# A change to a kernel

A Trainium2 kernel in raw Bass. Each change is traced through the code before it is run; then its result is given, and at the end why.

## The inputs

From the reference program:

~~~python
kernel_name = 'mk_vit_tower_d1_tok_img1024_r4_3ddd13'
~~~

The reference program's inputs, by name, type and shape:

~~~text
x: float32 [16, 3, 256, 256]
L0_tok_scharr: float32 [2, 1, 3, 3]
L0_attn_gamma: float32 [256]
L0_attn_beta: float32 [256]
L0_attn_LR: float32 [64]
L0_attn_LI: float32 [64]
L0_attn_CR: float32 [256, 64]
L0_attn_CI: float32 [256, 64]
L0_attn_D: float32 [256]
L0_ffn_w_gate: float32 [1024, 256]
L0_ffn_w_up: float32 [1024, 256]
L0_ffn_w_down: float32 [256, 1024]
~~~

## The kernel

This version passes the check below. Parts that the changes do not touch are left out, as marked.

~~~python
import math
from contextlib import ExitStack
from itertools import islice
import concourse.bass as bass
import numpy as np
from concourse import mybir
def build_vit_block(nc, x, scharr, gamma, beta, lam_re, lam_im, c_re, c_im, d_skip, w_gate, w_up, w_down, out):
    fp32, fp16, bf16, i32 = mybir.dt.float32, mybir.dt.float16, mybir.dt.bfloat16, mybir.dt.int32
    ALU, ACT, AX = mybir.AluOpType, mybir.ActivationFunctionType, mybir.AxisListType
    B, CH, L, H = x.shape
    P = 128
    S2 = L // P
    N = lam_re.shape[0]
    INNER = w_gate.shape[0]
    KC = H // P
    IC = INNER // P
    HI = INNER // 2
    assert 2 * N == P and S2 == 2 and KC == 2 and CH == 3
    GRAY = (0.2989, 0.587, 0.114)
    EPS = 1e-5
    CLIP = 1e-5
    QMAX = 127.0
    MAGIC = 1.5 * 2.0 ** 23
    HMAGIC = 1536.0
    XS = 256.0
    BS = 64.0
    ZS = 1024.0
    KS = 4096.0
# ... lines 29 to 34 stand in the diff
    NT = B * S2
    GT = 8
    LAG = 4
    PIECES = (4, 4, 4, 5, 5, 4, 3, 0)
    PRE = 4
    FINE = 16
# ... lines 41 to 43 left out
    TWO_PI = 2 * math.pi
    PI_A = 6.28125
    PI_B = round((TWO_PI - PI_A) * 2 ** 20) / 2 ** 20
    PI_C = float(np.float32(TWO_PI - PI_A - PI_B))
    PI_32 = float(np.nextafter(np.float32(math.pi), np.float32(0)))
    filters = nc.dram_tensor("filters", (H, P + L, 2), fp16, kind="Internal").ap()
    seam_rows = nc.dram_tensor("seam_rows", (S2, B, H), fp32, kind="Internal").ap()
    ctx = ExitStack()
    with ctx:
        def sb(name, shape, dt):
            return ctx.enter_context(nc.sbuf_tensor(name, shape, dt))
        def sem(name):
            return ctx.enter_context(nc.semaphore(name))
        psum = ctx.enter_context(nc.psum_tensor("psum", [P, 8, 512], fp32))
        bank = [psum[:, i, :] for i in range(8)]
        h = sb("h", [P, NT, H], fp32)
        zhi = sb("zhi", [P, NT, H], fp16)
        zlo = sb("zlo", [P, NT, H], fp16)
        wgT = sb("wgT", [P, KC, INNER], bf16)
        wuT = sb("wuT", [P, KC, INNER], bf16)
        wdT = sb("wdT", [P, IC, H], bf16)
        toe = sb("toe", [P, TS, CG, P, 2], fp16)
# ... lines 66 to 85 stand in the diff
        ones = sb("ones", [P, L], fp32)
        flip = sb("flip", [P, P], fp16)
        shift = sb("shift", [P, 3, P], fp32)
        taps = sb("taps", [P, 18], fp32)
        band = sb("band", [P, 6, P], fp32)
        bparts = sb("bparts", [P, 2, 6, P], fp16)
        wsum = sb("wsum", [P, 3], fp32)
        wmean = sb("wmean", [P, 3], fp32)
        winv = sb("winv", [P, 3], fp32)
        wq = sb("wq", [P, 3], fp32)
        sm = sb("sm", [P, 36], fp32)
        smi = sb("smi", [P, 2], i32)
        F = sb("F", [P, 14, 2 * FINE], fp32)
        FI = sb("FI", [P, 2 * FINE], i32)
        work = toe[:, :, :, :, :].rearrange("p q c l e -> p (q c l e)").bitcast(fp32)
# ... lines 101 to 107 stand in the diff
        ccT = sb("ccT", [P, H], fp32)
        ccTb = sb("ccTb", [P, H], fp32)
        gd = sb("gd", [P, 3, KC], fp32)
# ... lines 111 to 113 left out
        bias = sb("bias", [P, S2, H], fp32)
        ksc = sb("ksc", [P, 6], fp32)
        st = sb("st", [P, 8, 6], fp32)
        mv = sb("mv", [P, 8], fp32)
        nr = sb("nr", [P, 3, 8], fp32)
# ... lines 119 to 125 left out
        gsc = sb("gsc", [P, 3, NT], fp32)
        ptm = sb("ptm", [P, 4, 4], fp32)
# ... lines 128 to 134 stand in the diff
        s_fill = sem("s_fill")
        s_sel = sem("s_sel")
        s_c = sem("s_c")
# ... lines 138 to 144 stand in the diff
        s_tern = sem("s_tern")
        s_wT = sem("s_wT")
        s_wTs = sem("s_wTs")
        s_angle = sem("s_angle")
        s_sin = sem("s_sin")
        s_ccT = sem("s_ccT")
        s_ccTs = sem("s_ccTs")
        s_norm2 = sem("s_norm2")
        s_inv2 = sem("s_inv2")
        s_modes = sem("s_modes")
# ... lines 155 to 160 left out
        s_kpair = sem("s_kpair")
        s_kd = sem("s_kd")
        s_bias = sem("s_bias")
        s_red = sem("s_red")
        s_gray = sem("s_gray")
        s_g1 = sem("s_g1")
        s_ghi = sem("s_ghi")
        s_glo = sem("s_glo")
        s_edge = sem("s_edge")
        s_abs = sem("s_abs")
# ... lines 171 to 173 left out
        s_z = sem("s_z")
        s_zhi = sem("s_zhi")
        s_zlo = sem("s_zlo")
        s_flip = sem("s_flip")
        s_fhi = sem("s_fhi")
        s_flo = sem("s_flo")
        s_hb = sem("s_hb")
# ... lines 181 to 203 left out
        s_pTs = sem("s_pTs")
        s_y = sem("s_y")
# ... lines 206 to 211 stand in the diff
                self.eng, self.s, self.per, self.rnd, self.n = eng, s, per_round, rnd, 0
            def step(self, ins):
                self.n += 1
                ins.then_inc(self.s, 1)
# ... lines 216 to 229 left out
        def rsqrt_steps(v, y, yi, t):
            yield nc.vector.tensor_scalar(yi, v.bitcast(i32), -0.5, 1597463007.0, ALU.mult, ALU.add)
            src = yi.bitcast(fp32)
            for _ in range(3):
                yield nc.vector.tensor_tensor(t, src, src, op=ALU.mult)
# ... lines 235 to 246 stand in the diff
                eng.dma_start(seam_x[B * r:B * r + B, :, :],
                              x[:, :, P - 2 + r:P + 1 + r, :].rearrange("b c y w -> b c (y w)")).then_inc(s_seamx, 16)
            for half in (0, N):
                eng.dma_start(sm[half:half + N, 0:1], lam_re.rearrange("(n a) -> n a", a=1)).then_inc(s_small, 16)
                eng.dma_start(sm[half:half + N, 1:2], lam_im.rearrange("(n a) -> n a", a=1)).then_inc(s_small, 16)
            eng.dma_start(cc[:, :, 0, :], c_re.rearrange("(k p) n -> p k n", p=P)).then_inc(s_small, 16)
            eng.dma_start(cc[:, :, 1, :], c_im.rearrange("(k p) n -> p k n", p=P)).then_inc(s_small, 16)
# ... lines 254 to 259 left out
        def _(sp):
            view = x.rearrange("(k b) c (s p) w -> k s p (b c) w", b=2, s=S2)
            weights = (w_gate, w_up, w_down)
            def load_unit(u):
                if u >= UG:
                    sp.wait_ge(s_gray, u - UG + 1)
# ... lines 266 to 287 stand in the diff
                    sp.wait_ge(s_seam, 1)
                    sp.dma_start(seam_rows.rearrange("s b w -> (s b) w"), he[:, 0, :]).then_inc(s_seamd, 16)
# ... lines 290 to 304 stand in the diff
                    load_toeplitz(TS * r, q, 0)
            with sp.Fori(0, NG // TS) as r:
                for q in range(TS):
                    sp.wait_ge(s_conv, NG + TS * (r - 1) + q + 1)
# ... lines 309 to 315 left out
        def _(pool):
# ... lines 317 to 334 left out
            link = Chain(pool, s_p, 0, 0).step
            def ts(dst, src, a, b, op0, op1=ALU.bypass):
# ... lines 337 to 363 stand in the diff
                ts(k, k, MAGIC, None, ALU.subtract)
                ts(t, k, -LN2_HI, None, ALU.mult)
                tt(r, src, t, ALU.add)
# ... lines 367 to 378 stand in the diff
                for part in parts:
                    ts(t, k, -part, None, ALU.mult)
                    tt(r, r, t, ALU.add)
            pos, arg, kk, rr, tmp, mag, th, an0, an1, cosine, sine, er, ei, ft = (F[:, i, :] for i in range(14))
# ... lines 383 to 480 stand in the diff
                n = GT * r + i
                if r >= 2:
                    pool.wait_ge(s_xq, n - 2 * GT + 2)
                mean = fmv[:, i:i + 2].rearrange("p (i w) -> p i w", w=1).broadcast_to((P, 2, H))
                pool.tensor_tensor(cen_slots(r, i, 2), h[:, n:n + 2, :], mean, op=ALU.subtract).then_inc(s_cen, 1)
# ... lines 486 to 505 left out
        @block.scalar
        def _(act):
# ... lines 508 to 523 stand in the diff
                    act.wait_ge(s_h, u - 1)
# ... lines 525 to 575 stand in the diff
                    act.wait_ge(s_xsc, r + c // GT + 1)
                if from_start(r, c, 2):
                    act.wait_ge(s_xT, n - 1)
                nc.scalar.activation(xq[:, c % 2:c % 2 + 1, :], cen_slots(r + c // GT, c % GT, 1), ACT.Copy, bias=HMAGIC,
                                     scale=xsc[:, bass.ds(n, 1)]).then_inc(s_xq, 1)
# ... lines 581 to 631 left out
        def _(pe):
            T = nc.tensor
            def edges(u):
                if u == 0:
                    pe.wait_ge(s_band, 1)
                pe.wait_ge(s_glo, u + 1)
                if u >= 2:
                    pe.wait_ge(s_abs, u - 1)
                for o in range(2):
# ... lines 641 to 660 stand in the diff
                for k in range(KC):
# ... lines 662 to 686 stand in the diff
            def largest_tap():
                pe.wait_ge(s_kmax, 1)
# ... lines 689 to 710 stand in the diff
                    pe.wait_ge(s_cadd, free)
                for c in range(CG):
                    o = bank[bank_no][:, c * t_count:(c + 1) * t_count]
                    ch = bass.ds((g + q) * CG + c, 1)
                    zh = zhi[:, 0:t_count, ch].rearrange("p t o -> p (t o)")
                    zl = zlo[:, 0:t_count, ch].rearrange("p t o -> p (t o)")
                    T.matmul(o, toe[:, slot, c, :, 0], zh, start=True, stop=False)
                    T.matmul(o, toe[:, slot, c, :, 0], zl, start=False, stop=False)
                    last = T.matmul(o, toe[:, slot, c, :, 1], zh, start=False, stop=True)
# ... lines 720 to 733 stand in the diff
                n = GT * r + c
# ... lines 735 to 790 left out
        def _(dve):
            V = nc.vector
# ... lines 793 to 795 left out
            for dy in range(3):
                for o in range(2):
                    for dx in range(3):
                        m = band[:, 3 * o + dx, :]
                        tap = taps[:, 9 * o + 3 * dy + dx:9 * o + 3 * dy + dx + 1]
                        if dy == 0:
                            ins = V.tensor_scalar(m, shift[:, 0, :], tap, None, ALU.mult)
                        else:
                            ins = V.scalar_tensor_tensor(out=m, in0=shift[:, dy, :], scalar=tap, in1=m, op0=ALU.mult, op1=ALU.add)
# ... lines 805 to 825 stand in the diff
                link(V.tensor_copy(ccT[:, :], bank[7][:, 0:H]))
                V.tensor_tensor(ccTb[:, :], ccT[:, :], beta_b[:, :], op=ALU.mult).then_inc(s_ccTs, 1)
                link(V.tensor_tensor(d_b[:, :], d_b[:, :], beta_b[:, :], op=ALU.mult))
                link(V.tensor_tensor(gd[:, 2, :], gd[:, 0, :], gd[:, 1, :], op=ALU.mult))
            def inverse_norm():
                dve.wait_ge(s_norm2, 1)
# ... lines 832 to 857 left out
            def filter_parts():
# ... lines 859 to 865 left out
                link(V.tensor_scalar(kf[:, :, :], kf[:, :, :], ksc[:, 3:4], None, ALU.mult))
                link(V.tensor_copy(kpair[:, :, P:, 0], kf[:, :, :]))
# ... lines 868 to 880 stand in the diff
            def token_scales(g):
                dve.wait_ge(s_st, 2 * (g + 1))
                ch = Chain(dve, s_nr, 14, g)
                v, y, t = (nr[:, i, :] for i in range(3))
                for ins in moment_steps(st, mv[:, :], v, t, (1.0 + EPS) / ZS ** 2, (EPS / ZS) ** 2):
                    ch.step(ins)
                for ins in rsqrt_steps(v, y, nri[:, :], t):
# ... lines 888 to 936 stand in the diff
                V.scalar_tensor_tensor(out=dst, in0=bank[bank_no][:, 0:CG * tiles].rearrange("p (c t) -> p t c", c=CG),
# ... lines 938 to 947 stand in the diff
                dve.wait_ge(s_fst, GT * (r + 1))
                ch = Chain(dve, s_mom, 4, r)
# ... lines 950 to 1050 left out
    for i, (shape, dtype) in enumerate(_OUTS):
# ... lines 1052 to 1057 left out
~~~

## The check

Each version is built for the chip and then run in the instruction-level simulator with its race detector on. The run must end, and the outputs must be finite and agree with the reference within bounds. A version can fail by a data race, a semaphore race, a deadlock, NaN or inf, wrong values, a read of memory that it has not written, or a refusal by the build. The simulator fills memory that was never written with NaN and refuses most reads of bytes that still belong to an earlier tile.

## Change 1, to the kernel above

~~~diff
--- before.py
+++ after.py
@@ -29,6 +29,7 @@
     UG = 4
     NU = B // 2 * S2
     NUG = NU // UG
+    GS, PS = 4, 3
     CG = 16
     NG = H // CG
     TS = 4
@@ -66,20 +67,24 @@
         img = sb("img", [P, UG * 2 * CH * H], fp32)
         img_u = img[:, :].rearrange("p (q b c w) -> p q b c w", q=UG, b=2, c=CH)
         cen = img[:, 0:2 * GT * H].rearrange("p (i w) -> p i w", w=H)
-        raw = sb("raw", [P, IC * H], fp32)
-        gate = raw[:, :].rearrange("p (a n) -> p a n", a=2)
-        gray = sb("gray", [P, 2, 2, H], fp32)
-        gparts = sb("gparts", [P, 2, 2, 2, H + 2], fp16)
+        raw0 = sb("raw0", [P, IC * H], fp32)
+        gate = raw0[:, :].rearrange("p (a n) -> p a n", a=2)
+        WN = IC * H
+        raw = (raw0[:, :], img[:, 0:WN], img[:, WN:2 * WN])
+        mixed = sb("mixed", [P, GS * 2 * H], fp32)
+        gray = mixed[:, :].rearrange("p (u b w) -> p u b w", u=GS, b=2)
+        gparts = sb("gparts", [P, PS, 2, 2, H + 2], fp16)
         maps = sb("maps", [P, 2, 2, 2, H], fp32)
         z32 = sb("z32", [P, 2, UG, H], fp32)
         znat = sb("znat", [P, 2, 2, UG, H], fp16)
         prod = z32[:, :, :, :].rearrange("p s b w -> p (s b w)").rearrange("p (a n) -> p a n", a=2)
         pq = sb("pq", [P, 2, INNER], fp16)
-        tern = pq[:, :, :].rearrange("p a n -> p (a n)").bitcast(bf16)
-        pT = sb("pT", [P, 2, IC, P], bf16)
-        xq = sb("xq", [P, 2, H], fp16)
-        xT = sb("xT", [P, 2, KC, P], bf16)
-        ysb = sb("ysb", [P, 2, H], fp32)
+        tern = (pq[:, :, :].rearrange("p a n -> p (a n)").bitcast(bf16),
+                img[:, 2 * WN:5 * WN // 2].bitcast(bf16), img[:, 5 * WN // 2:3 * WN].bitcast(bf16))
+        pT = mixed[:, 0:INNER].bitcast(bf16).rearrange("p (a o t) -> p a o t", a=2, o=IC)
+        ysb = mixed[:, INNER:INNER + 2 * H].rearrange("p (a n) -> p a n", a=2)
+        xq = mixed[:, INNER + 2 * H:INNER + 3 * H].bitcast(fp16).rearrange("p (a n) -> p a n", a=2)
+        xT = mixed[:, INNER + 3 * H:INNER + 4 * H].bitcast(bf16).rearrange("p (a k t) -> p a k t", a=2, k=KC)
         ident32 = sb("ident32", [P, P], fp32)
         ident16 = sb("ident16", [P, P], fp16)
         identb = sb("identb", [P, P], bf16)
@@ -101,7 +106,6 @@
         basis, basis_sum, basis_tmp = (work[:, i * L:(i + 1) * L] for i in range(3))
         ge = work[0:2 * B, 18 * L:18 * L + 3 * (H + 2)].rearrange("p (y w) -> p y w", y=3)
         he = work[0:2 * B, 22 * L:24 * L].rearrange("p (o w) -> p o w", o=2)
-        unused = work[:, 32 * L - INNER * KC:]
         seam_x = work[0:2 * B, 8 * L:8 * L + CH * 3 * H].rearrange("p (c w) -> p c w", c=CH)
         kf = work[:, 3 * L:(3 + KC) * L].rearrange("p (k l) -> p k l", l=L)
         cc = sb("cc", [P, KC, 2, N], fp32)
@@ -128,7 +132,6 @@
         ysc = sb("ysc", [P, GT], fp32)
         s_small = sem("s_small")
         s_taps = sem("s_taps")
-        s_he = sem("s_he")
         s_seamx = sem("s_seamx")
         s_raw = sem("s_raw")
         s_img = [sem(f"s_img{q}") for q in range(UG)]
@@ -138,7 +141,7 @@
         s_p = sem("s_p")
         s_seam = sem("s_seam")
         s_seamd = sem("s_seamd")
-        s_patch = sem("s_patch")
+        s_patch = [sem(f"s_patch{g}") for g in range(NUG)]
         s_band = sem("s_band")
         s_wsum = sem("s_wsum")
         s_wtot = sem("s_wtot")
@@ -206,6 +209,7 @@
         s_out = sem("s_out")
         s_store = sem("s_store")
         NSMALL = 12
+        TAIL = NU + 10
         block = ctx.enter_context(nc.Block())
         class Chain:
             def __init__(self, eng, s, per_round, rnd):
@@ -235,12 +239,13 @@
                 yield nc.vector.scalar_tensor_tensor(out=t, in0=t, scalar=-0.5, in1=v, op0=ALU.mult, op1=ALU.mult)
                 yield nc.vector.scalar_tensor_tensor(out=y, in0=t, scalar=1.5, in1=src, op0=ALU.add, op1=ALU.mult)
                 src = y
-        def turned_at(g, j):
-            return B * (j % 2) + 4 * g + 2 * (j // 2)
+        def pair_at(m):
+            g, j = divmod(m, UG)
+            return g, j % 2, 2 * (j // 2), B * (j % 2) + UG * g + 2 * (j // 2)
         def cen_slots(r, i, count):
             return cen[:, bass.ds((r % 2) * GT + i, count), :]
         def conv_bank(g):
-            return 6 + g % 2 if g < NG + PRE else 7
+            return 4 + g % 4 if g < NG + PRE else 7
         def load_small(eng):
             eng.dma_start(taps[:, :], scharr.rearrange("o i y x -> i (o y x)").broadcast_to((P, 18))).then_inc(s_taps, 16)
             for r in range(2):
@@ -266,22 +271,21 @@
                 sp.dma_start(img_u[:, u % UG].rearrange("p b c w -> p (b c) w"), view[u // 2, u % 2]).then_inc(s_img[u % UG], 16)
             def load_weights(i):
                 if i:
-                    sp.wait_ge(s_tern, i)
-                dst = raw[:, :].rearrange("p (o n) -> p o n", n=weights[i].shape[1])
+                    sp.wait_ge(s_gray, NU)
+                dst = raw[i].rearrange("p (o n) -> p o n", n=weights[i].shape[1])
                 sp.dma_start(dst, weights[i].rearrange("(o p) n -> p o n", p=P)).then_inc(s_raw, 16)
             def patch(g):
                 sp.wait_ge(s_h, UG * (g + 1))
                 for s in range(S2):
                     row = (P - 1) * (1 - s)
                     sp.dma_start(h[row:row + 1, B * s + 4 * g:B * s + 4 * g + 4, :],
-                                 seam_rows[s:s + 1, 4 * g:4 * g + 4, :]).then_inc(s_patch, 16)
+                                 seam_rows[s:s + 1, 4 * g:4 * g + 4, :]).then_inc(s_patch[g], 16)
             def load_toeplitz(g, q, off):
                 rows = filters[bass.ds((g + q) * CG, CG), off + 1:off + 2, 0:1]
                 src = bass.AP(rows.tensor, rows.offset, [[2, P], [2 * (P + L), CG], [1, 2 * P]])
                 sp.dma_start(toe[:, q].rearrange("p c l e -> p c (l e)"), src).then_inc(s_toe[q], 16)
             for u in range(UG):
                 load_unit(u)
-            load_weights(0)
             for u in range(UG, NU):
                 load_unit(u)
                 if u == 6:
@@ -290,15 +294,17 @@
                     sp.wait_ge(s_seamd, 16)
                 if u % UG == UG - 1:
                     patch(u // UG - 1)
-                if u in (6, 9):
-                    load_weights(u // 3 - 1)
+                if u == 8:
+                    load_weights(0)
+            for i in (1, 2):
+                load_weights(i)
+            patch(NUG - 1)
             sp.wait_ge(s_kpair, 1)
             sp.dma_start(filters.rearrange("(k p) l c -> p k (l c)", p=P),
                          kpair[:, :, :, :].rearrange("p k l c -> p k (l c)")).then_inc(s_kd, 16)
             sp.wait_ge(s_kd, 16)
             for q in range(TS):
                 load_toeplitz(0, q, 0)
-            patch(NUG - 1)
             with sp.Fori(1, NG // TS) as r:
                 for q in range(TS):
                     sp.wait_ge(s_conv, TS * (r - 1) + q + 1)
@@ -337,27 +343,6 @@
                 link(pool.tensor_scalar(dst, src, a, b, op0=op0, op1=op1))
             def tt(dst, p, q, op):
                 link(pool.tensor_tensor(dst, p, q, op=op))
-            def seam(part):
-                gx = ge[:, :, 1:H + 1]
-                sx = seam_x.rearrange("p c (y w) -> p c y w", w=H)
-                tmp = pT[0:2 * B].rearrange("p a o t -> p (a o t)").bitcast(fp32)
-                if part == 0:
-                    pool.wait_ge(s_taps, 16)
-                    pool.wait_ge(s_seamx, 32)
-                    pool.wait_ge(s_fill, 11)
-                    ts(gx, sx[:, 0], GRAY[0], None, ALU.mult)
-                    for c in (1, 2):
-                        t = tmp[:, 0:3 * H].rearrange("p (y w) -> p y w", w=H)
-                        ts(t, sx[:, c], GRAY[c], None, ALU.mult)
-                        tt(gx, gx, t, ALU.add)
-                    return
-                for i in range(3 * part - 3, 3 * part):
-                    src = ge[:, i // 3, i % 3:i % 3 + H]
-                    dst = he[:, :, :] if i == 0 else tmp[:, 0:2 * H].rearrange("p (o w) -> p o w", w=H)
-                    for o in range(2):
-                        ts(dst[:, o, :], src, taps[0:2 * B, 9 * o + i:9 * o + i + 1], None, ALU.mult)
-                    if i:
-                        tt(he[:, :, :], he[:, :, :], dst, ALU.add)
             def exponential(dst, src, k, r, t, ki):
                 ts(src, src, -87.0, 88.0, ALU.max, ALU.min)
                 ts(k, src, 1.0 / math.log(2.0), MAGIC, ALU.mult, ALU.add)
@@ -367,12 +352,16 @@
                 ts(t, k, -LN2_LO, None, ALU.mult)
                 tt(r, r, t, ALU.add)
                 ts(dst, r, EXP_C[8], None, ALU.mult)
+                yield
                 for i in range(7, 0, -1):
                     ts(dst, dst, EXP_C[i], None, ALU.add)
                     tt(dst, dst, r, ALU.mult)
+                    if i == 4:
+                        yield
                 ts(dst, dst, 1.0, None, ALU.add)
                 ts(ki, k, 127.0, 8388608.0, ALU.add, ALU.mult)
                 tt(dst, dst, ki.bitcast(fp32), ALU.mult)
+                yield
             def turn(r, k, t, parts):
                 ts(k, r, 1.0 / TWO_PI, MAGIC, ALU.mult, ALU.add)
                 ts(k, k, MAGIC, None, ALU.subtract)
@@ -383,98 +372,88 @@
             decay, freq = sm[:, 2:3], sm[:, 3:4]
             cph, sph = sm[:, 10:11], sm[:, 11:12]
             t1, t2, co, si, xr, xi, dn, gr, gi, hr, hi, inv = (sm[:, 12 + i:13 + i] for i in range(12))
-            def modes(part):
-                if part == 0:
-                    pool.wait_ge(s_small, 16 * NSMALL)
-                    exponential(sm[:, 2:4], sm[:, 0:2], sm[:, 4:6], sm[:, 6:8], sm[:, 8:10], smi[:, :])
-                    link(pool.tensor_copy(pos, FI[:, :]))
-                    ts(arg, pos, decay, -1.0, ALU.mult, ALU.mult)
-                elif part == 1:
-                    exponential(mag, arg, kk, rr, tmp, FI[:, :])
-                elif part == 2:
-                    ts(th, pos, freq, None, ALU.mult)
-                    turn(th, kk, tmp, (PI_A, PI_B, PI_C))
-                    for i, ang in enumerate((an0, an1)):
-                        ts(ang, th, (1 - i) * math.pi / 2, None, ALU.add)
-                        turn(ang, kk, tmp, (PI_A, PI_B + PI_C))
-                        pool.tensor_scalar(ang, ang, PI_32, -PI_32, op0=ALU.min, op1=ALU.max).then_inc(s_angle, 1)
-                    for lo, quarter in ((0, 0), (N, 1)):
-                        link(pool.memset(sm[lo:lo + N, 10:11], 1.0 - quarter))
-                        link(pool.memset(sm[lo:lo + N, 11:12], float(quarter)))
-                    tt(t1, freq, freq, ALU.mult)
-                    tt(t2, decay, decay, ALU.mult)
-                    pool.tensor_tensor(dn, t1, t2, op=ALU.add).then_inc(s_norm2, 1)
-                else:
-                    pool.wait_ge(s_sin, 2)
-                    tt(er, mag, cosine, ALU.mult)
-                    tt(ei, mag, sine, ALU.mult)
-                    ts(xr, er[:, 1:2], -1.0, None, ALU.add)
-                    xi = ei[:, 1:2]
-                    tt(t1, decay, xr, ALU.mult)
-                    tt(t2, freq, xi, ALU.mult)
-                    tt(gr, t2, t1, ALU.subtract)
-                    tt(t1, freq, xr, ALU.mult)
-                    tt(t2, decay, xi, ALU.mult)
-                    tt(gi, t1, t2, ALU.add)
-                    pool.wait_ge(s_inv2, 1)
-                    tt(gr, gr, inv, ALU.mult)
-                    ts(gi, gi, inv, -1.0, ALU.mult, ALU.mult)
-                    tt(t1, gi, sph, ALU.mult)
-                    tt(t2, gr, cph, ALU.mult)
-                    tt(hr, t2, t1, ALU.subtract)
-                    tt(t1, gi, cph, ALU.mult)
-                    tt(t2, gr, sph, ALU.mult)
-                    tt(hi, t1, t2, ALU.add)
-                    cr, ci = er[:, FINE:], ei[:, FINE:]
-                    ta, tb = tmp[:, 0:FINE], tmp[:, FINE:]
-                    ts(ta, cr, hr, None, ALU.mult)
-                    ts(tb, ci, hi, None, ALU.mult)
-                    tt(ft[:, 0:FINE], ta, tb, ALU.subtract)
-                    ts(ta, ci, hr, None, ALU.mult)
-                    ts(tb, cr, hi, None, ALU.mult)
-                    pool.tensor_tensor(ft[:, FINE:], ta, tb, op=ALU.add)\
-                        .then_inc(s_modes, 1)
-            def low_gray(u):
-                pool.wait_ge(s_ghi, u + 1)
-                if u == 0:
-                    pool.wait_ge(s_fill, 6)
-                s = u % 2
-                pool.tensor_tensor(gparts[:, s, 1, :, 1:H + 1], gray[:, s], gparts[:, s, 0, :, 1:H + 1], op=ALU.subtract).then_inc(s_glo, 1)
+            def modes():
+                pool.wait_ge(s_small, 16 * NSMALL)
+                yield from exponential(sm[:, 2:4], sm[:, 0:2], sm[:, 4:6], sm[:, 6:8], sm[:, 8:10], smi[:, :])
+                link(pool.tensor_copy(pos, FI[:, :]))
+                tt(t1, freq, freq, ALU.mult)
+                tt(t2, decay, decay, ALU.mult)
+                pool.tensor_tensor(dn, t1, t2, op=ALU.add).then_inc(s_norm2, 1)
+                ts(th, pos, freq, None, ALU.mult)
+                turn(th, kk, tmp, (PI_A, PI_B, PI_C))
+                yield
+                for i, ang in enumerate((an0, an1)):
+                    ts(ang, th, (1 - i) * math.pi / 2, None, ALU.add)
+                    turn(ang, kk, tmp, (PI_A, PI_B + PI_C))
+                    pool.tensor_scalar(ang, ang, PI_32, -PI_32, op0=ALU.min, op1=ALU.max).then_inc(s_angle, 1)
+                    yield
+                ts(arg, pos, decay, -1.0, ALU.mult, ALU.mult)
+                yield from exponential(mag, arg, kk, rr, tmp, FI[:, :])
+                for lo, quarter in ((0, 0), (N, 1)):
+                    link(pool.memset(sm[lo:lo + N, 10:11], 1.0 - quarter))
+                    link(pool.memset(sm[lo:lo + N, 11:12], float(quarter)))
+                yield
+                pool.wait_ge(s_sin, 2)
+                tt(er, mag, cosine, ALU.mult)
+                tt(ei, mag, sine, ALU.mult)
+                ts(xr, er[:, 1:2], -1.0, None, ALU.add)
+                xi = ei[:, 1:2]
+                tt(t1, decay, xr, ALU.mult)
+                tt(t2, freq, xi, ALU.mult)
+                tt(gr, t2, t1, ALU.subtract)
+                tt(t1, freq, xr, ALU.mult)
+                tt(t2, decay, xi, ALU.mult)
+                tt(gi, t1, t2, ALU.add)
+                yield
+                pool.wait_ge(s_inv2, 1)
+                tt(gr, gr, inv, ALU.mult)
+                ts(gi, gi, inv, -1.0, ALU.mult, ALU.mult)
+                tt(t1, gi, sph, ALU.mult)
+                tt(t2, gr, cph, ALU.mult)
+                tt(hr, t2, t1, ALU.subtract)
+                tt(t1, gi, cph, ALU.mult)
+                tt(t2, gr, sph, ALU.mult)
+                tt(hi, t1, t2, ALU.add)
+                yield
+                cr, ci = er[:, FINE:], ei[:, FINE:]
+                ta, tb = tmp[:, 0:FINE], tmp[:, FINE:]
+                ts(ta, cr, hr, None, ALU.mult)
+                ts(tb, ci, hi, None, ALU.mult)
+                tt(ft[:, 0:FINE], ta, tb, ALU.subtract)
+                ts(ta, ci, hr, None, ALU.mult)
+                ts(tb, cr, hi, None, ALU.mult)
+                pool.tensor_tensor(ft[:, FINE:], ta, tb, op=ALU.add).then_inc(s_modes, 1)
+                yield
             def edge_sum(u):
                 pool.wait_ge(s_abs, u + 1)
                 t = B * (u % 2) + 2 * (u // 2)
                 pool.tensor_tensor(h[:, t:t + 2, :], maps[:, u % 2, 0], maps[:, u % 2, 1], op=ALU.add).then_inc(s_h, 1)
             def low_parts(g):
-                pool.wait_ge(s_zhi, g + 1)
-                if g:
-                    pool.wait_ge(s_flip, 4 * g)
-                pool.tensor_tensor(znat[:, 1], z32[:, :, :, :], znat[:, 0], op=ALU.subtract).then_inc(s_zlo, 1)
-            def add_bias(g):
-                pool.wait_ge(s_z, g + 1)
-                if g == 0:
-                    pool.wait_ge(s_bias, 1)
+                for m in range(UG * g, UG * g + UG):
+                    pool.wait_ge(s_zhi, m + 1)
+                    if m >= UG:
+                        pool.wait_ge(s_flip, m - UG + 1)
+                    _, s, q, _ = pair_at(m)
+                    pool.tensor_tensor(znat[:, 1, s, q:q + 2, :], z32[:, s, q:q + 2, :], znat[:, 0, s, q:q + 2, :],
+                                       op=ALU.subtract).then_inc(s_zlo, 1)
+            powers = modes()
+            for _ in islice(powers, 3):
+                pass
+            for k in range(NU + 2):
+                if 1 <= k <= NU:
+                    edge_sum(k - 1)
+                if k < NU:
+                    next(powers, None)
+                g, c = divmod(k - 9, UG)
+                if 0 <= g < NUG - 1 and c == 0:
+                    low_parts(g)
+            pool.wait_ge(s_z, UG * NUG)
+            pool.wait_ge(s_bias, 1)
+            with pool.Fori(0, NG) as r:
+                ch = bass.ds(CG * r, CG)
                 for s in range(S2):
-                    t = slice(B * s + 4 * g, B * s + 4 * g + 4)
-                    pool.tensor_tensor(h[:, t, :], h[:, t, :], bias[:, s:s + 1, :].broadcast_to((P, 4, H)), op=ALU.add).then_inc(s_hb, 1)
-            seam(0)
-            for u in range(NU + 1):
-                if u < NU:
-                    low_gray(u)
-                if 1 <= u <= NU:
-                    edge_sum(u - 1)
-                if 1 <= u <= 3:
-                    seam(u)
-                if u == 3:
-                    pool.tensor_scalar(he[:, :, :], he[:, :, :], 0.5, None, op0=ALU.mult).then_inc(s_he, 1)
-                if 4 <= u <= 7:
-                    modes(u - 4)
-                if u >= 8 and u % UG == 0:
-                    low_parts(u // UG - 2)
-                if u >= 12 and u % UG == 1:
-                    add_bias(u // UG - 3)
-            low_parts(NUG - 1)
-            for g in (NUG - 3, NUG - 2, NUG - 1):
-                add_bias(g)
+                    t = slice(B * s, B * s + B)
+                    pool.tensor_tensor(h[:, t, ch], h[:, t, ch], bias[:, s:s + 1, ch].broadcast_to((P, B, CG)), op=ALU.add).then_inc(s_hb, 1)
             def centre(r, i):
                 if i == 0:
                     pool.wait_ge(s_mom, 4 * (r + 1))
@@ -508,16 +487,16 @@
             load_small(act)
             def red(u):
                 act.wait_ge(s_img[u % UG], 16 * (u // UG + 1))
-                if u >= 2:
-                    act.wait_ge(s_glo, u - 1)
-                nc.scalar.activation(gray[:, u % 2], img_u[:, u % UG, :, 0, :], ACT.Copy, scale=GRAY[0] * XS).then_inc(s_red, 1)
+                if u >= GS:
+                    act.wait_ge(s_glo, u - GS + 1)
+                nc.scalar.activation(gray[:, u % GS], img_u[:, u % UG, :, 0, :], ACT.Copy, scale=GRAY[0] * XS).then_inc(s_red, 1)
             def high_gray(u):
                 act.wait_ge(s_gray, u + 1)
                 if u == 0:
                     act.wait_ge(s_fill, 6)
-                if u >= 2:
-                    act.wait_ge(s_edge, u - 1)
-                nc.scalar.activation(gparts[:, u % 2, 0, :, 1:H + 1], gray[:, u % 2], ACT.Copy).then_inc(s_ghi, 1)
+                if u >= PS:
+                    act.wait_ge(s_edge, u - PS + 1)
+                nc.scalar.activation(gparts[:, u % PS, 0, :, 1:H + 1], gray[:, u % GS], ACT.Copy).then_inc(s_ghi, 1)
             def magnitudes(u):
                 act.wait_ge(s_edge, u + 1)
                 if u >= 2:
@@ -525,51 +504,59 @@
                 nc.scalar.activation(maps[:, u % 2].rearrange("p o b w -> p o (b w)"), psum[:, 2 * (u % 2):2 * (u % 2) + 2, :],
                                      ACT.Abs, scale=1.0 / (XS * BS)).then_inc(s_abs, 1)
             def high_parts(g):
-                act.wait_ge(s_z, g + 1)
-                if g:
-                    act.wait_ge(s_flip, 4 * g)
-                nc.scalar.activation(znat[:, 0], z32[:, :, :, :], ACT.Copy).then_inc(s_zhi, 1)
-            def high_turned(g):
-                for j in range(4):
-                    act.wait_ge(s_flip, 4 * g + j + 1)
-                    t = turned_at(g, j)
-                    nc.scalar.activation(zhi[:, t:t + 2, :], bank[4].rearrange("p (b w) -> p b w", b=2), ACT.Copy).then_inc(s_fhi, 1)
+                for m in range(UG * g, UG * g + UG):
+                    act.wait_ge(s_z, m + 1)
+                    if m >= UG:
+                        act.wait_ge(s_flip, m - UG + 1)
+                    _, s, q, _ = pair_at(m)
+                    nc.scalar.activation(znat[:, 0, s, q:q + 2, :], z32[:, s, q:q + 2, :], ACT.Copy).then_inc(s_zhi, 1)
+            def high_turned(m):
+                act.wait_ge(s_flip, m + 1)
+                t = pair_at(m)[3]
+                nc.scalar.activation(zhi[:, t:t + 2, :], bank[4 + 2 * (m % 2)].rearrange("p (b w) -> p b w", b=2), ACT.Copy).then_inc(s_fhi, 1)
             def weight_sum(i):
                 act.wait_ge(s_raw, 16 * (i + 1))
-                nc.scalar.activation(unused, raw[:, :], ACT.Abs,
-                                     accum_out=wsum[:, i:i + 1]).then_inc(s_wsum, 2)
+                if i == 0:
+                    act.wait_ge(s_abs, NU)
+                else:
+                    act.wait_ge(s_wsum, i)
+                nc.scalar.activation(psum[:, 0:4, :].rearrange("p j n -> p (j n)"), raw[i], ACT.Abs,
+                                     accum_out=wsum[:, i:i + 1]).then_inc(s_wsum, 1)
             def weight_back(i):
                 for k in range(KC):
                     act.wait_ge(s_wT, KC * i + k + 1)
-                    src = bank[6].bitcast(bf16)
+                    src = bank[k % 2].bitcast(bf16)
                     if i < 2:
                         nc.scalar.activation((wgT, wuT)[i][:, k, :], src, ACT.Copy).then_inc(s_wTs, 1)
                     else:
                         nc.scalar.activation(wdT[:, :, k * P:(k + 1) * P], src.rearrange("p (o n) -> p o n", n=P),
                                              ACT.Copy).then_inc(s_wTs, 1)
             red(0)
-            for u in range(NU + 1):
-                if u + 1 < NU:
-                    red(u + 1)
-                if u < NU:
-                    high_gray(u)
-                if u >= 1:
-                    magnitudes(u - 1)
-                if u in (1, 5, 8):
-                    weight_sum({1: 0, 5: 1, 8: 2}[u])
-                if u in (4, 7, 11):
-                    weight_back({4: 0, 7: 1, 11: 2}[u])
-                if u == 7:
+            red(1)
+            high_gray(0)
+            for k in range(TAIL):
+                if k + 2 < NU:
+                    red(k + 2)
+                if k + 1 < NU:
+                    high_gray(k + 1)
+                if 1 <= k <= NU:
+                    magnitudes(k - 1)
+                if k == 5:
                     for i in range(2):
                         act.wait_ge(s_angle, i + 1)
                         nc.scalar.activation(F[:, 9 + i, :], F[:, 7 + i, :], ACT.Sin).then_inc(s_sin, 1)
-                if u >= 8 and u % UG == 0:
-                    high_parts(u // UG - 2)
-                if u >= 9 and u % UG == 1:
-                    high_turned(u // UG - 2)
-            high_turned(NUG - 2)
-            high_parts(NUG - 1)
-            high_turned(NUG - 1)
+                if k == NU:
+                    for i in range(3):
+                        weight_sum(i)
+                g, c = divmod(k - 9, UG)
+                if 0 <= g < NUG and c == 0:
+                    high_parts(g)
+                g, c = divmod(k - 11, UG)
+                if 0 <= g < NUG and c < 2:
+                    high_turned(UG * g + 2 * c)
+                    high_turned(UG * g + 2 * c + 1)
+            for i in range(3):
+                weight_back(i)
             def x_quantize(r, c):
                 n = GT * r + c
                 if c % GT == 0:
@@ -641,20 +628,21 @@
                     dst = bank[2 * (u % 2) + o]
                     for dx in range(3):
                         for i, (bp, gp) in enumerate(((0, 0), (0, 1), (1, 0))):
-                            last = T.matmul(dst, bparts[:, bp, 3 * o + dx, :], gparts[:, u % 2, gp, :, dx:dx + H],
+                            last = T.matmul(dst, bparts[:, bp, 3 * o + dx, :], gparts[:, u % PS, gp, :, dx:dx + H],
                                             start=(dx + i == 0), stop=(dx + i == 4))
                 last.then_inc(s_edge, 1)
-            def turn_round(g):
-                pe.wait_ge(s_zlo, g + 1)
-                if g == 0:
+            def turn_round(m):
+                pe.wait_ge(s_zlo, m + 1)
+                if m == 0:
                     pe.wait_ge(s_sel, 7)
-                for j in range(4):
-                    if 4 * g + j:
-                        pe.wait_ge(s_fhi, 4 * g + j)
-                        pe.wait_ge(s_flo, 4 * g + j)
-                    q = 2 * (j // 2)
-                    T.matmul(bank[4], flip[:, :], znat[:, 0, j % 2, q:q + 2, :], start=True, stop=True)
-                    T.matmul(bank[5], flip[:, :], znat[:, 1, j % 2, q:q + 2, :], start=True, stop=True).then_inc(s_flip, 1)
+                if m == UG:
+                    pe.wait_ge(s_kpair, 1)
+                if m >= 2:
+                    pe.wait_ge(s_fhi, m - 1)
+                    pe.wait_ge(s_flo, m - 1)
+                _, s, q, _ = pair_at(m)
+                T.matmul(bank[4 + 2 * (m % 2)], flip[:, :], znat[:, 0, s, q:q + 2, :], start=True, stop=True)
+                T.matmul(bank[5 + 2 * (m % 2)], flip[:, :], znat[:, 1, s, q:q + 2, :], start=True, stop=True).then_inc(s_flip, 1)
             def modes_transposed():
                 pe.wait_ge(s_small, 16 * NSMALL)
                 pe.wait_ge(s_sel, 7)
@@ -662,25 +650,23 @@
                     last = T.transpose(bank[7][:, k * P:(k + 1) * P], cc[:, k].rearrange("p a n -> p (a n)"), ident32[:, :])
                 last.then_inc(s_ccT, 1)
             def weight_total(i):
-                pe.wait_ge(s_wsum, 2 * i + 2)
-                if i == 0:
-                    pe.wait_ge(s_ccTs, 1)
-                T.matmul(bank[7][:, i:i + 1], ones[:, 0:P], wsum[:, i:i + 1], start=True, stop=True).then_inc(s_wtot, 1)
+                pe.wait_ge(s_wsum, 3)
+                T.matmul(bank[i][:, 0:1], ones[:, 0:P], wsum[:, i:i + 1], start=True, stop=True).then_inc(s_wtot, 1)
             def weight_transposed(i):
                 pe.wait_ge(s_tern, i + 1)
                 for k in range(KC):
-                    if KC * i + k:
-                        pe.wait_ge(s_wTs, KC * i + k)
+                    if KC * i + k >= 2:
+                        pe.wait_ge(s_wTs, KC * i + k - 1)
                     for o in range(IC):
                         at = o * H + k * P if i < 2 else k * INNER + o * P
-                        last = T.transpose(bank[6][:, 64 * o:64 * o + 64].bitcast(bf16), tern[:, at:at + P], identb[:, :])
+                        last = T.transpose(bank[k % 2][:, 64 * o:64 * o + 64].bitcast(bf16), tern[i][:, at:at + P], identb[:, :])
                     last.then_inc(s_wT, 1)
             def filter_products():
                 pe.wait_ge(s_basis, 1)
-                pe.wait_ge(s_tern, 3)
+                pe.wait_ge(s_fhi, UG)
+                pe.wait_ge(s_flo, UG)
                 for k in range(KC):
                     T.matmul(bank[7][:, k * L:(k + 1) * L], ccT[:, k * P:(k + 1) * P], basis, start=True, stop=True)
-                pe.wait_ge(s_wTs, 3 * KC)
                 for s in range(S2):
                     last = T.matmul(bank[6][:, s * H:(s + 1) * H], basis_sum[:, s * P:(s + 1) * P], ccTb[:, :], start=True, stop=True)
                 last.then_inc(s_K, 1)
@@ -689,22 +675,22 @@
                 T.transpose(bank[7][0:1, 0:P], ksc[:, 0:1], ident32[:, :]).then_inc(s_kmT, 1)
                 pe.wait_ge(s_krow, 1)
                 T.matmul(bank[7][:, 256:257], ones[0:1, 0:P], ksc[0:1, 1:2], start=True, stop=True).then_inc(s_kbc, 1)
-            for u in range(NU):
-                edges(u)
-                if u == 2:
+            for k in range(TAIL):
+                if k < NU:
+                    edges(k)
+                if k == 2:
                     modes_transposed()
-                if u in (3, 6, 9):
-                    weight_total(u // 3 - 1)
-                if u in (4, 7, 10):
-                    weight_transposed(u // 3 - 1)
-                if u == 11:
+                if k == 12:
                     filter_products()
-                if u == 12:
+                if k == 13:
                     largest_tap()
-                if u >= 9 and u % UG == 1:
-                    turn_round(u // UG - 2)
-            turn_round(NUG - 2)
-            turn_round(NUG - 1)
+                g, c = divmod(k - 10, UG)
+                if 0 <= g < NUG and c < 2:
+                    turn_round(UG * g + 2 * c)
+                    turn_round(UG * g + 2 * c + 1)
+                if k == NU:
+                    for i in range(3):
+                        weight_total(i)
             def convolve(g, q, slot, t_count, rnd, bank_no, free):
                 pe.wait_ge(s_toe[slot], 16 * (rnd + 1))
                 if free is not None:
@@ -720,14 +706,16 @@
                 last.then_inc(s_conv, 1)
             def convolve_far(i):
                 g = NG + i
-                convolve(i, 0, i % TS, B, g // TS, conv_bank(g), g - 1 if g < NG + PRE else g)
-            pe.wait_ge(s_fhi, 4 * NUG)
-            pe.wait_ge(s_flo, 4 * NUG)
+                convolve(i, 0, i % TS, B, g // TS, conv_bank(g), g - 3 if g < NG + PRE else g)
+            pe.wait_ge(s_fhi, UG * NUG)
+            pe.wait_ge(s_flo, UG * NUG)
             for q in range(TS):
-                convolve(0, q, q, NT, 0, 6 + q % 2, q - 1 if q >= 2 else None)
+                convolve(0, q, q, NT, 0, conv_bank(q), None)
             with pe.Fori(1, NG // TS) as r:
                 for q in range(TS):
-                    convolve(TS * r, q, q, NT, r, 6 + q % 2, TS * r + q - 1)
+                    convolve(TS * r, q, q, NT, r, conv_bank(q), TS * r + q - 3)
+            for i in range(3):
+                weight_transposed(i)
             for i in range(PRE):
                 convolve_far(i)
             def x_transpose(r, c):
@@ -805,21 +793,36 @@
                 link(ins)
             link(V.tensor_copy(bparts[:, 0], band[:, :, :]))
             V.tensor_tensor(bparts[:, 1], band[:, :, :], bparts[:, 0], op=ALU.subtract).then_inc(s_band, 1)
+            def seam_gray():
+                dve.wait_ge(s_seamx, 32)
+                dve.wait_ge(s_fill, 11)
+                gx = ge[:, :, 1:H + 1]
+                sx = seam_x.rearrange("p c (y w) -> p c y w", w=H)
+                link(V.tensor_scalar(gx, sx[:, 0], GRAY[0] / 2, None, ALU.mult))
+                for c in (1, 2):
+                    link(V.scalar_tensor_tensor(out=gx, in0=sx[:, c], scalar=GRAY[c] / 2, in1=gx, op0=ALU.mult, op1=ALU.add))
+            def seam_taps(y):
+                for dx in range(3):
+                    for o in range(2):
+                        tap = taps[0:2 * B, 9 * o + 3 * y + dx:9 * o + 3 * y + dx + 1]
+                        if y == dx == 0:
+                            ins = V.tensor_scalar(he[:, o, :], ge[:, 0, 0:H], tap, None, ALU.mult)
+                        else:
+                            ins = V.scalar_tensor_tensor(out=he[:, o, :], in0=ge[:, y, dx:dx + H], scalar=tap, in1=he[:, o, :],
+                                                         op0=ALU.mult, op1=ALU.add)
+                    link(ins)
             def seam_sum():
-                dve.wait_ge(s_he, 1)
                 link(V.scalar_tensor_tensor(out=he[:, :, :], in0=he[:, :, :], scalar=-1.0, in1=he[:, :, :], op0=ALU.mult, op1=ALU.max))
                 V.tensor_tensor(he[:, 0, :], he[:, 0, :], he[:, 1, :], op=ALU.add).then_inc(s_seam, 1)
             def ternary(i):
                 dve.wait_ge(s_wtot, i + 1)
                 c = slice(i, i + 1)
-                link(V.tensor_scalar(wmean[:, c], bank[7][:, c], 1.0 / (INNER * H), CLIP, ALU.mult, ALU.max))
+                link(V.tensor_scalar(wmean[:, c], bank[i][:, 0:1], 1.0 / (INNER * H), CLIP, ALU.mult, ALU.max))
                 link(V.reciprocal(winv[:, c], wmean[:, c]))
                 link(V.tensor_scalar(wq[:, c], wmean[:, c], 1.0 / QMAX, None, ALU.mult))
-                link(V.tensor_scalar(raw[:, :], raw[:, :], winv[:, c], -1.0, ALU.mult, ALU.max))
-                link(V.tensor_scalar(raw[:, :], raw[:, :], 1.0, MAGIC, ALU.min, ALU.add))
-                if i:
-                    dve.wait_ge(s_wT, KC * i)
-                V.tensor_scalar(tern, raw[:, :], MAGIC, None, ALU.subtract).then_inc(s_tern, 1)
+                link(V.tensor_scalar(raw[i], raw[i], winv[:, c], -1.0, ALU.mult, ALU.max))
+                link(V.tensor_scalar(raw[i], raw[i], 1.0, MAGIC, ALU.min, ALU.add))
+                V.tensor_scalar(tern[i], raw[i], MAGIC, None, ALU.subtract).then_inc(s_tern, 1)
             def mode_matrices():
                 dve.wait_ge(s_ccT, 1)
                 dve.wait_ge(s_small, 16 * NSMALL)
@@ -868,13 +871,17 @@
                 V.tensor_tensor(kpair[:, :, P:, 1], kf[:, :, :], kpair[:, :, P:, 0], op=ALU.subtract).then_inc(s_kpair, 1)
             def to_gray(u):
                 dve.wait_ge(s_red, u + 1)
-                dst, q = gray[:, u % 2], u % UG
+                dst, q = gray[:, u % GS], u % UG
                 V.scalar_tensor_tensor(out=dst, in0=img_u[:, q, :, 1, :], scalar=GRAY[1] * XS, in1=dst, op0=ALU.mult, op1=ALU.add).then_inc(s_g1, 1)
                 dve.wait_ge(s_g1, u + 1)
                 V.scalar_tensor_tensor(out=dst, in0=img_u[:, q, :, 2, :], scalar=GRAY[2] * XS, in1=dst, op0=ALU.mult, op1=ALU.add).then_inc(s_gray, 1)
+            def low_gray(u):
+                dve.wait_ge(s_ghi, u + 1)
+                V.tensor_tensor(gparts[:, u % PS, 1, :, 1:H + 1], gray[:, u % GS], gparts[:, u % PS, 0, :, 1:H + 1],
+                                op=ALU.subtract).then_inc(s_glo, 1)
             def token_stats(g, s):
                 if s == 0:
-                    dve.wait_ge(s_patch, 32 * (g + 1))
+                    dve.wait_ge(s_patch[g], 32)
                 for i in range(4):
                     ins = V.bn_stats(st[:, 4 * s + i, :], h[:, B * s + 4 * g + i, :])
                 ins.then_inc(s_st, 1)
@@ -888,49 +895,63 @@
                     ch.step(ins)
                 ch.end()
             def tokens(g):
-                if g:
-                    dve.wait_ge(s_zlo, g)
-                for n in range(8):
-                    ins = V.tensor_scalar(z32[:, n // 4, n % 4, :], h[:, B * (n // 4) + 4 * g + n % 4, :], mv[:, n:n + 1], nr[:, 1, n:n + 1],
-                                          ALU.subtract, ALU.mult)
-                ins.then_inc(s_z, 1)
-            def low_turned(g):
-                for j in range(4):
-                    dve.wait_ge(s_flip, 4 * g + j + 1)
-                    t = turned_at(g, j)
-                    V.tensor_copy(zlo[:, t:t + 2, :], bank[5].rearrange("p (b w) -> p b w", b=2)).then_inc(s_flo, 1)
-            for u in range(NU):
-                to_gray(u)
-                if u == 2:
+                for m in range(UG * g, UG * g + UG):
+                    if m >= UG:
+                        dve.wait_ge(s_zlo, m - UG + 1)
+                    _, s, q, t = pair_at(m)
+                    for i in range(2):
+                        n = 4 * s + q + i
+                        ins = V.tensor_scalar(z32[:, s, q + i, :], h[:, t + i, :], mv[:, n:n + 1], nr[:, 1, n:n + 1], ALU.subtract, ALU.mult)
+                    ins.then_inc(s_z, 1)
+            def last_low_parts():
+                for m in range(UG * (NUG - 1), UG * NUG):
+                    dve.wait_ge(s_zhi, m + 1)
+                    dve.wait_ge(s_flip, m - UG + 1)
+                    _, s, q, _ = pair_at(m)
+                    V.tensor_tensor(znat[:, 1, s, q:q + 2, :], z32[:, s, q:q + 2, :], znat[:, 0, s, q:q + 2, :],
+                                    op=ALU.subtract).then_inc(s_zlo, 1)
+            def low_turned(m):
+                dve.wait_ge(s_flip, m + 1)
+                t = pair_at(m)[3]
+                V.tensor_copy(zlo[:, t:t + 2, :], bank[5 + 2 * (m % 2)].rearrange("p (b w) -> p b w", b=2)).then_inc(s_flo, 1)
+            to_gray(0)
+            for k in range(TAIL):
+                if k < NU:
+                    low_gray(k)
+                if k + 1 < NU:
+                    to_gray(k + 1)
+                if k == 0:
+                    seam_gray()
+                if 1 <= k <= 3:
+                    seam_taps(k - 1)
+                if k == 3:
+                    seam_sum()
+                if k == 4:
                     mode_matrices()
-                if u == 4:
-                    seam_sum()
-                if u in (3, 6, 9):
-                    ternary(u // 3 - 1)
-                if u == 7:
+                if k == 5:
                     inverse_norm()
-                if u == 10:
+                if k == 12:
                     mode_basis()
-                if u == 11:
+                if k == 14:
                     filter_taps()
-                if u == 12:
+                if k == 15:
                     filter_parts()
-                g, c = u // UG - 1, u % UG
-                if g >= 0:
-                    if c in (1, 2):
-                        token_stats(g, c - 1)
+                g, c = divmod(k - 7, UG)
+                if 0 <= g < NUG:
+                    if c < 2:
+                        token_stats(g, c)
+                    if c == 1:
+                        token_scales(g)
                     if c == 2:
-                        token_scales(g)
-                    if c == 3:
                         tokens(g)
-                if g >= 1 and c == 1:
-                    low_turned(g - 1)
-            low_turned(NUG - 2)
-            token_stats(NUG - 1, 0)
-            token_stats(NUG - 1, 1)
-            token_scales(NUG - 1)
-            tokens(NUG - 1)
-            low_turned(NUG - 1)
+                        if g == NUG - 1:
+                            last_low_parts()
+                g, c = divmod(k - 12, UG)
+                if 0 <= g < NUG and c < 2:
+                    low_turned(UG * g + 2 * c)
+                    low_turned(UG * g + 2 * c + 1)
+                if k == NU + 1:
+                    ternary(0)
             def add_conv(g, q, t0, tiles, count, bank_no):
                 dve.wait_ge(s_conv, count + 1)
                 dst = h[:, t0:t0 + tiles, bass.ds((g + q) * CG, CG)]
@@ -938,10 +959,16 @@
                                        scalar=ksc[:, 4:5], in1=dst, op0=ALU.mult, op1=ALU.add).then_inc(s_cadd, 1)
             def add_far(i):
                 add_conv(i, 0, B, B, NG + i, conv_bank(NG + i))
-            dve.wait_ge(s_hb, S2 * NUG)
-            with dve.Fori(0, NG // TS) as r:
+            def add_both(r, q):
+                dve.wait_ge(s_hb, S2 * (TS * r + q + 1))
+                add_conv(TS * r, q, 0, NT, TS * r + q, conv_bank(q))
+            ternary(1)
+            for q in range(TS):
+                add_both(0, q)
+            ternary(2)
+            with dve.Fori(1, NG // TS) as r:
                 for q in range(TS):
-                    add_conv(TS * r, q, 0, NT, TS * r + q, 6 + q % 2)
+                    add_both(r, q)
             def stats(r, i):
                 V.bn_stats(fst[:, i, :], h[:, GT * r + i, :]).then_inc(s_fst, 1)
             def moments(r):
~~~

### Trace

1. Hunks in order.
   - Constants: `GS, PS = 4, 3`.
   - Buffers: `raw` becomes `raw0` plus two img slices; `mixed` holds gray, and later pT, ysb, xq, xT; gparts gets 3 slots; tern gets three places; `unused` goes.
   - Semaphores: `s_he` goes, `s_patch` becomes a list, `s_raw` stays one semaphore.
   - `pair_at` is added; conv banks become 4 to 7.
   - SP: `load_weights(i)` waits on `s_gray` instead of `s_tern`; loads 1 and 2 follow the unit loop; `patch(NUG - 1)` moves.
   - Pool: seam and low_gray leave, modes becomes a generator, low parts go per pair, bias goes per channel group.
   - ACT: red and high_gray run ahead, turned copies use banks 4 and 6, weight sums write banks 0 to 3.
   - PE: turns use banks 4 to 7, totals use bank i, weight transposes follow the convolution.
   - DVE: takes seam and low_gray; `last_low_parts`, three ternary calls, `add_both`.

2. Sizes. H = L = 256 and `16 * NT` columns fill a 512-column bank, so NT = 32, B = 16, NU = 16, NUG = 4, NG = 16. Transposes of 64 fp32 per o fill a bank, so IC = 8, INNER = 1024, WN = 2048. img has 4*2*3*256 = 6144 = 3*WN fp32. raw[1] is 0:2048, raw[2] is 2048:4096, tern[1] is 4096:5120, tern[2] is 5120:6144. mixed has 2048: pT 0:1024, ysb 1024:1536, xq 1536:1792, xT 1792:2048. The views fit and are disjoint.

3. Gray ring. red(4) waits `s_glo` 1, the last reader of gray slot 0. high_gray(3) waits `s_edge` 1, the last PE read of gparts slot 0. low_gray on DVE waits `s_ghi`, which carries the edge wait and `s_fill` 6. The ring holds. The gparts border fill stands in left-out lines.

4. Do weight loads 1 and 2 overwrite live image data? They wait `s_gray` 16; to_gray(15) follows red(15) through `s_red`, and all earlier units precede it in DVE's semaphore chain. cen reuses 0:4096 only after `s_mom`, which DVE raises after ternary(1) and ternary(2). The bytes are safe.

5. Seam on DVE: `s_seamx` 32 and `s_fill` 11 come first, linking separates dependent steps, and the factor 1/2 folded into the gray is linear. The o=0 instruction of each tap is unlinked, but o=1 touches another row and its link follows on the in-order engine. `he` is ready at k = 3, while SP waits at u = 6, whose image slots need only s_gray 3. No cycle.

6. Is there a cycle around k = 12? PE filter_products waits `s_flo` 4, given by DVE at k = 13. DVE needs ghi 14: high_gray(13), in ACT k = 12, waits s_edge 11, already given. It also needs red(14), which waits glo 11. largest_tap waits for filter_taps at DVE k = 14; that needs high_gray(14) with edge 12, given. turn_round(4) waits `s_kpair` from k = 15, where ghi 16 needs edge 13, given. The modes generator has 13 chunks, 3 taken before the loop and 10 at k = 0 to 9, before mode_basis; angles come out by k = 2, before ACT's Sin at k = 5. No cycle.

7. Banks. Turn m uses 4/5 or 6/7 and waits fhi, flo m-1, releasing turn m-2. Filter banks 6 and 7 are entered after fhi, flo 4 and left before m = 4 through `s_kpair`. Convolution starts after fhi, flo 16. At r = 1, q = 0, count 4 uses bank 4 and waits cadd 1. Weight sums write banks 0 to 3 after `s_abs` 16; totals wait s_wsum 3. Could weight_transposed(0) hit bank 1 while ternary(1) reads it? The convolution loop waited cadd 13, and DVE's first add stands after ternary(1). Later adds, after ternary(2), are needed too. Closed.

8. Patches. DVE calls token_stats(g) at k = 7 + 4g. Units up to 4g+7 are already made gray before that iteration reaches its patch wait, so patch(g+1) can be in flight meanwhile. With `s_patch[g]` and a wait for 32, both DMAs of a group count alone. This closes.

9. Now `s_raw`. Load 0 is issued at u == 8, and afterwards:
   `for i in (1, 2): load_weights(i)` with `if i: sp.wait_ge(s_gray, NU)` and `.then_inc(s_raw, 16)`.
   The wait on `s_gray` 16 says nothing about load 0. The second call's wait is the same value and passes at once. So loads 1 and 2 are in flight together, and load 0 need not have ended either.

10. Who waits? Only weight_sum: `act.wait_ge(s_raw, 16 * (i + 1))`, at 16, 32 and 48. Formerly load 1 waited `s_tern` 1, which lies behind weight_sum(0) and its wait for 16; each threshold had one possible DMA. That link is gone. Take load 0 complete (16), load 1 at 10 of 16 and load 2 at 6 of 16: the sum is 32 and weight_sum(1) passes with raw[1] partly unwritten by load 1. Likewise 16 can be reached from pieces of all three. The Trainium skill's DMA page says that two DMAs in flight sharing a semaphore let the earlier wait pass before its data has landed, and that completion is not FIFO per issuing engine.

11. Does another line order them? `weight_sum(1)` waits `s_wsum` 1 as well, which concerns only the first sum. SP has no wait on `s_raw` or `s_wsum` between the loads. The increments of load 2 are unordered with the wait for 32 on every schedule, since SP issues it without regard to ACT. Nothing closes this.

12. Remaining: bias adds follow s_z 16 and `s_bias`; add_both waits two increments per group, in Pool order; tern is transposed after `s_tern` i+1. These hold. The only fault met is the shared `s_raw`: the waits for 16 and 32 can be met by increments of different DMAs. The forecast is a semaphore race report; a data race on raw[1] is its consequence and ranks behind it.

Verdict before the run: it fails with a semaphore race (chance of passing: 8 in 100).

### Result

The version failed with a semaphore race.

~~~text
SemaphoreRace: Activation (I-1028) waits for semaphore $103 s_raw >= 32, which can be met by SP (I-94) (incremented it to 32) and also by SP (I-96) (incremented it to 48): on hardware the wait may pass after either.
~~~

## Trying a fix

Steps 9 to 11 found it: SP (I-94) is load 1 and SP (I-96) load 2, both adding 16 to s_raw. The Activation wait I-1028 for 32 is weight_sum(1), with nothing ordering either load's increments before the other's. Each load needs its own count; the wait for 16 has the same slip.

~~~diff
--- before.py
+++ after.py
@@ -134,5 +134,5 @@
         s_taps = sem("s_taps")
         s_seamx = sem("s_seamx")
-        s_raw = sem("s_raw")
+        s_raw = [sem(f"s_raw{i}") for i in range(3)]
         s_img = [sem(f"s_img{q}") for q in range(UG)]
         s_fill = sem("s_fill")
@@ -274,5 +274,5 @@
                     sp.wait_ge(s_gray, NU)
                 dst = raw[i].rearrange("p (o n) -> p o n", n=weights[i].shape[1])
-                sp.dma_start(dst, weights[i].rearrange("(o p) n -> p o n", p=P)).then_inc(s_raw, 16)
+                sp.dma_start(dst, weights[i].rearrange("(o p) n -> p o n", p=P)).then_inc(s_raw[i], 16)
             def patch(g):
                 sp.wait_ge(s_h, UG * (g + 1))
@@ -516,5 +516,5 @@
                 nc.scalar.activation(zhi[:, t:t + 2, :], bank[4 + 2 * (m % 2)].rearrange("p (b w) -> p b w", b=2), ACT.Copy).then_inc(s_fhi, 1)
             def weight_sum(i):
-                act.wait_ge(s_raw, 16 * (i + 1))
+                act.wait_ge(s_raw[i], 16)
                 if i == 0:
                     act.wait_ge(s_abs, NU)
~~~

Each s_raw semaphore now receives 16 from exactly one DMA, so weight_sum(i) passes only after its own load has landed, and loads 1 and 2 may still overlap. Two more semaphores are taken, which likely fit. A left-out line that uses s_raw would break the build. The s_zlo handover from Pool to DVE holds, because tokens(3) waits for 12 first. A later fault in unprinted code remains possible. Chance of passing: 82 in 100.

The patched version passed the check.

The pass confirms that three separate semaphores remove the reported race and that the rest of the change runs in the simulator; the patched version was not run on a chip. The patch cures the fault and gives up no overlap, only two more semaphores. The try was wrong that the wait for 16 has the same slip. SP issues load 0 before units 9 to 15, and `s_gray` 16 stands behind the full count of unit 15 on its `s_img` semaphore. Both DMAs move 128 partitions and so use all 16 engines. On each engine the increment of unit 15 lands only after the earlier writes of that engine, the increment of load 0 among them. Load 0 has therefore raised `s_raw` to 16 before load 1 is issued. The forecast's remark on left-out uses of `s_raw` was a guess, and the build found none.

## Why change 1 failed

In the passing kernel load 1 waited `s_tern` 1, behind `weight_sum(0)`, and load 2 waited `s_tern` 2, behind `weight_sum(1)`. Each threshold then had one possible DMA.

The rule is on the Trainium skill's DMA page: engines finish independently, and with two DMAs in flight on one semaphore the wait can pass before the earlier data has landed. A chip could therefore sum a partly loaded `raw[1]` (not run).

The trace in hindsight. The forecast before the first run was right. Steps 9 to 11 decided it. Step 7 has a false count, "The convolution loop waited cadd 13": the last trip is r = 3, q = 3, so `TS * r + q - 3` is 12. Its conclusion stands, since the fifth add already follows `ternary(2)`. Step 9 is wrong that load 0 need not have ended when loads 1 and 2 are in flight: `s_gray` 16 follows unit 15, whose increments on the same engines land after those of load 0. So the claim in steps 10 and 12 that the wait for 16 can be met by other loads is false too. The wait for 32, which the message names, is the one at fault. Step 3 left the gparts border fill to left-out lines. The patched version keeps the rings, banks, patches and chunk order of steps 3 to 8, which settles those doubts for the simulator only.

To carry over. When a change gives serial DMAs separate destinations and drops the waits between them, check whether they still share a completion semaphore. A wait on a cumulative count needs every later increment ordered behind it, or behind the increments that it counts.
